# A change to a kernel

A Trainium2 kernel in raw Bass. Each change is traced through the code before it is run; then its result is given, and at the end why.

## The kernel

This version passes the check below.

~~~python
import concourse.bass as bass
from concourse import mybir
from contextlib import ExitStack
TILE, TILES, QUADS = 128, 2, 4
ONE_HOT = 11
STEP, ROWS_OF_CHUNK = 13, 9
def dlrm_tower_kernel(nc, dense, ids, ids_hot, tables, tables_hot, w_top1, b_top1, w_top2, b_top2, w_top3, scratch, out):
    fp32 = mybir.dt.float32
    fp32r = mybir.dt.float32r
    i32 = mybir.dt.int32
    ALU = mybir.AluOpType
    ACT = mybir.ActivationFunctionType
    P = 128
    D = dense.shape[0]
    B = dense.shape[1]
    NX = len(tables_hot)
    NV = len(tables)
    F = NV + NX + 1
    J, Q = QUADS, 32
    N = P * TILES
    R = TILES * Q
    U = B // N
    GROUPS = [range(g, min(g + 4, NV)) for g in range(0, NV, 4)]
    NG = len(GROUPS)
    QB = 16
    NP = F * (F - 1) // 2
    ZC = 3
    ZP = NP // ZC
    H1, H2 = w_top1.shape[1], w_top2.shape[1]
    M1, M2 = H1 // P, H2 // P
    V = tables_hot[0].shape[0]
    VC = 8
    VP = V // VC
    VA = VP // 16 * 16
    NC = (NX + 1) // 2
    RS = 3
    FX = F + STEP
    assert STEP * F == NP and ROWS_OF_CHUNK * STEP == ZP and TILES * NG % 2 == 0 and V == VC * VP
    assert M1 == 4 and M2 == 2 and U * N == B and U > 3 and NG == 4
    PIECES = 6
    ctx = ExitStack()
    with ctx:
        def sb_(name, shape, dt=fp32):
            return ctx.enter_context(nc.sbuf_tensor(name, shape, dt))
        def sem(name):
            return ctx.enter_context(nc.semaphore(name))
        idx = sb_("idx", [P, U * TILES, NV], i32)
        emb = [sb_(f"emb{t}", [P, NV + t, D]) for t in range(TILES)]
        embT = sb_("embT", [P, TILES, P * F + 32 - F])
        idx_hot = [sb_(f"idx_hot{s}", [P, 2 * N]) for s in range(RS)]
        row_i = sb_("row_i", [P, 1], i32)
        less_row = sb_("less_row", [P, 1])
        hot = [sb_(f"hot{s}", [VP, VC, N], fp32r) for s in range(2)]
        tab_hi = sb_("tab_hi", [VP, NX, VC, D], fp32r)
        tab_lo = sb_("tab_lo", [VP, NX, VC, D], fp32r)
        denseT = sb_("denseT", [P, J, R])
        dense_hi = sb_("dense_hi", [P, N], fp32r)
        dense_lo = sb_("dense_lo", [P, N], fp32r)
        gram = sb_("gram", [P, F, R])
        pairs = sb_("pairs", [P, ZC, N])
        pairs_hi = sb_("pairs_hi", [ZP + 1, ZC, N], fp32r)
        pairs_lo = sb_("pairs_lo", [ZP + 1, ZC, N], fp32r)
        h_hi = sb_("h_hi", [P, M1, N], fp32r)
        h_lo = sb_("h_lo", [P, M1, N], fp32r)
        h2 = sb_("h2", [P, M2, N])
        y = sb_("y", [P, U * TILES])
        wz_hi = sb_("wz_hi", [ZP + 1, ZC, H1], fp32r)
        wz_lo = sb_("wz_lo", [ZP + 1, ZC, H1], fp32r)
        wd_hi = sb_("wd_hi", [P, H1], fp32r)
        wd_lo = sb_("wd_lo", [P, H1], fp32r)
        w2_hi = sb_("w2_hi", [P, M1, H2], fp32r)
        w2_lo = sb_("w2_lo", [P, M1, H2], fp32r)
        w3 = sb_("w3", [P, M2])
        b2 = sb_("b2", [P, M2])
        ident = sb_("ident", [P, P])
        def flat(ap):
            return ap if len(ap.shape) == 2 else ap.rearrange("p a b -> p (a b)")
        stage = [flat(gram[:, :, :])[:, 0:VC * D], flat(emb[1][:, 0:8, :]), flat(emb[1][:, 8:16, :])]
        STAGE_OF = [0, 1, 2, 0, 1, 2, 0, 2, 0, 2, 0]
        EMB1_FREE = [max(k for k in range(NX) if STAGE_OF[k] == s) + 1 for s in (1, 1, 2, 2)]
        piece = [flat(h2[:, :, :]), flat(pairs[:, :, :])[:, 0:H1]]
        assert VC * D <= F * R and NX <= len(STAGE_OF) and M2 * N == H1 and NV == 15
        def bank(name):
            return ctx.enter_context(nc.psum_tensor(name, [P, 512], fp32))
        tp = [bank(f"tp{i}") for i in range(2)]
        op = [bank(f"op{i}") for i in range(2)]
        gp = [bank(f"gp{i}") for i in range(2)]
        wp = [bank(f"wp{i}") for i in range(2)]
        s_ident = sem("s_ident")
        s_zero = sem("s_zero")
        s_pad = sem("s_pad")
        s_ones = sem("s_ones")
        s_rowi = sem("s_rowi")
        s_less_row = sem("s_less_row")
        s_stage = [sem(f"s_stage{s}") for s in range(3)]
        s_piece = [sem(f"s_piece{s}") for s in range(2)]
        s_sum = sem("s_sum")
        tab_hi_done = sem("tab_hi_done")
        tab_lo_done = sem("tab_lo_done")
        w_hi_done = sem("w_hi_done")
        w_lo_done = sem("w_lo_done")
        s_small = sem("s_small")
        s_idx = sem("s_idx")
        s_dense = sem("s_dense")
        s_emb = [[sem(f"s_emb{t}_{g}") for g in range(NG)] for t in range(TILES)]
        s_idx_hot = [sem(f"s_idx_hot{s}") for s in range(RS)]
        idx_float = sem("idx_float")
        hot_made = sem("hot_made")
        op_full = [sem(f"op_full{b}") for b in range(2)]
        op_free = [sem(f"op_free{b}") for b in range(2)]
        tp_full = [sem(f"tp_full{b}") for b in range(2)]
        tp_free = [sem(f"tp_free{b}") for b in range(2)]
        gp_full = [sem(f"gp_full{b}") for b in range(2)]
        gp_free = [sem(f"gp_free{b}") for b in range(2)]
        s_scratch = sem("s_scratch")
        s_pairs = [sem(f"s_pairs{c}") for c in range(ZC)]
        pairs_hi_done = sem("pairs_hi_done")
        pairs_cut = sem("pairs_cut")
        dense_hi_done = sem("dense_hi_done")
        dense_cut = sem("dense_cut")
        l1_full = sem("l1_full")
        h_hi_done = sem("h_hi_done")
        h_cut = sem("h_cut")
        l2_full = sem("l2_full")
        h2_done = sem("h2_done")
        l3_full = sem("l3_full")
        y_done = sem("y_done")
        s_out = sem("s_out")
        def wait(eng, semaphore, value):
            if value > 0:
                eng.wait_ge(semaphore, value)
        def number(u, t, g):
            return (u * TILES + t) * NG + g
        def wait_of_parity(eng, semaphores, last):
            for b in range(2):
                wait(eng, semaphores[b], (last - b) // 2 + 1)
        T_AFTER = {0: (0, 0), 1: (0, 1), 2: (0, 2), 3: (0, 3), 5: (1, 0), 6: (1, 1), 7: (1, 2), 8: (1, 3)}
        T_FIRST = {1: [(0, 0)], 3: [(0, 1)], 5: [(0, 2)], 7: [(0, 3)], 8: [(1, 0)], 10: [(1, 1), (1, 2), (1, 3)]}
        FLOAT_AFTER = {1: 2, 3: 3, 5: 4, 7: 5}
        PIECE_AFTER = {1: 0, 2: 1, 3: 2, 4: 3, 5: 4, 6: 5}
        PAIRS_AFTER, PAIRS_AFTER_FIRST = 7, 10
        assert NC == 6 and NC % RS == 0
        block = ctx.enter_context(nc.Block())
        @block.sync
        def _(sp):
            def load_chunk(m):
                v, c = m // NC, m % NC
                if v == U:
                    return
                if m >= RS:
                    old = m - RS
                    sp.wait_ge(hot_made, old // NC * NX + min(old % NC * 2 + 2, NX))
                width = N * min(2, NX - 2 * c)
                sp.dma_start(idx_hot[m % RS][:, 0:width].bitcast(i32),
                             ids_hot[v:v + 1, 2 * c * N:2 * c * N + width].to_broadcast([P, width])
                             ).then_inc(s_idx_hot[m % RS], 16)
            def load_table(k):
                s = STAGE_OF[k]
                wait(sp, tab_lo_done, max([i + 1 for i in range(k) if STAGE_OF[i] == s], default=0))
                rows = tables_hot[k].rearrange("(p c) d -> p (c d)", c=VC)
                for part in (slice(0, VA), slice(VA, VP)):
                    sp.dma_start(stage[s][part, :], rows[part, :]).then_inc(s_stage[s], 16)
            def load_piece(i):
                if i >= 2:
                    sp.wait_ge(w_lo_done, i - 1)
                if i < ZC:
                    sp.dma_start(piece[i % 2][0:ZP, :], w_top1[D + i * ZP:D + (i + 1) * ZP, :]).then_inc(s_piece[i % 2], 16)
                    if i == ZC - 1:
                        sp.dma_start(piece[i % 2][ZP:ZP + 1, :], b_top1).then_inc(s_piece[i % 2], 16)
                elif i < ZC + 2:
                    k = 2 * (i - ZC)
                    sp.dma_start(piece[i % 2].rearrange("p (k n) -> p k n", n=H2),
                                 w_top2[k * P:(k + 2) * P, :].rearrange("(k p) n -> p k n", p=P)).then_inc(s_piece[i % 2], 16)
                else:
                    sp.dma_start(piece[1], w_top1[D + NP:, :]).then_inc(s_piece[1], 16)
                    sp.wait_ge(w_lo_done, i)
                    sp.dma_start(piece[0], w_top1[0:D, :]).then_inc(s_piece[0], 16)
            def load_dense(u):
                if u:
                    sp.wait_ge(dense_cut, u)
                    sp.wait_ge(tp_free[0], number(u - 1, 1, 0) // 2 + 1)
                sp.dma_start(flat(denseT[:, :, :]), dense[:, u * N:(u + 1) * N]).then_inc(s_dense, 16)
            def write_gram(u):
                for b in range(2):
                    sp.wait_ge(gp_free[b], (u + 1) * TILES)
                if u:
                    for c in range(ZC):
                        sp.wait_ge(s_pairs[c], u * ROWS_OF_CHUNK * 16)
                sp.dma_start(scratch[:, 0:F, :], gram[:, :, :]).then_inc(s_scratch, 16)
                sp.dma_start(scratch[:, F:FX, :], gram[:, 0:STEP, :]).then_inc(s_scratch, 16)
            def read_pairs(u):
                wait(sp, pairs_cut, u)
                sp.wait_ge(s_scratch, (u + 1) * 32)
                for f in range(F):
                    c, at = f // ROWS_OF_CHUNK, f % ROWS_OF_CHUNK * STEP
                    sp.dma_start(pairs[at:at + STEP, c, :].rearrange("p (j r) -> p j r", r=R),
                                 scratch.rearrange("(j f) g r -> f g j r", f=32)[f, f + 1:f + 1 + STEP, :, :]
                                 ).then_inc(s_pairs[c], 16)
            sp.dma_start(flat(idx[:, :, :]), ids).then_inc(s_idx, 16)
            load_chunk(0)
            load_table(0)
            load_table(1)
            load_chunk(1)
            load_table(2)
            load_dense(0)
            load_chunk(2)
            for k in range(3, NX):
                load_table(k)
                if k in (4, 6, 8):
                    load_chunk(k // 2 + 1)
            load_piece(0)
            load_piece(1)
            sp.dma_start(w3[:, :], w_top3).then_inc(s_small, 16)
            sp.dma_start(b2[:, :], b_top2).then_inc(s_small, 16)
            for m in range(NC, NC + RS):
                load_chunk(m)
            for u in range(U):
                if u + 1 < U:
                    load_chunk((u + 1) * NC + 3)
                    load_dense(u + 1)
                write_gram(u)
                if u == 0:
                    load_piece(2)
                    load_piece(3)
                    load_chunk(NC + 4)
                    load_piece(4)
                    load_piece(5)
                    load_chunk(NC + 5)
                    sp.wait_ge(w_lo_done, PIECES)
                    sp.wait_ge(s_ones, 1)
                read_pairs(u)
                if u + 1 < U:
                    if u:
                        load_chunk((u + 1) * NC + 4)
                        load_chunk((u + 1) * NC + 5)
                    for c in range(3):
                        load_chunk((u + 2) * NC + c)
        @block.gpsimd
        def _(pool):
            nc.gpsimd.memset(ident[:, :], 0.0).then_inc(s_zero, 1)
            nc.gpsimd.iota(row_i[:, :], [[1, 1]], base=0, channel_multiplier=VC).then_inc(s_rowi, 1)
            nc.gpsimd.memset(embT[:, :, P * F:], 0.0).then_inc(s_pad, 1)
            pool.wait_ge(s_zero, 1)
            nc.gpsimd.affine_select(out=ident[:, :], in_=ident[:, :], compare_op=ALU.not_equal, fill=1.0,
                                    base=0, pattern=[[-1, P]], channel_multiplier=1).then_inc(s_ident, 1)
            pool.wait_ge(s_idx, 16)
            for u in range(U):
                for t in range(TILES):
                    for g, vectors in enumerate(GROUPS):
                        if u:
                            n = number(u - 1, t, g)
                            pool.wait_ge(tp_full[n % 2], n // 2 + 1)
                        elif t == 1:
                            pool.wait_ge(tab_lo_done, EMB1_FREE[g])
                        for f in vectors:
                            nc.gpsimd.indirect_dma_start(
                                emb[t][:, f, :], None, tables[f],
                                bass.IndirectOffsetOnAxis(ap=idx[:, u * TILES + t, f:f + 1], axis=0),
                            ).then_inc(s_emb[t][g], 16)
        def piece_of(i):
            if i < ZC:
                rows = ZP + (i == ZC - 1)
                return piece[i % 2][0:rows, :], wz_hi[0:rows, i, :], wz_lo[0:rows, i, :]
            if i < ZC + 2:
                ks = slice(2 * (i - ZC), 2 * (i - ZC) + 2)
                return piece[i % 2], flat(w2_hi[:, ks, :]), flat(w2_lo[:, ks, :])
            return piece[0], wd_hi[:, :], wd_lo[:, :]
        PIECE_COMES = [[(0, 16)], [(1, 16)], [(0, 48)], [(1, 32)], [(0, 64)], [(1, 48), (0, 80)]]
        @block.vector
        def _(dve):
            def make_hot(v, k):
                n = v * NX + k
                if v == U:
                    return
                m = v * NC + k // 2
                if n >= 2:
                    dve.wait_ge(op_full[n % 2], (n - 2) // 2 + 1)
                dve.wait_ge(idx_float, m + 1)
                ids_of = idx_hot[m % RS][0:VP, k % 2 * N:(k % 2 + 1) * N]
                for c in range(VC):
                    last = nc.vector.tensor_scalar(hot[n % 2][:, c, :], ids_of, float(c), None, ALU.is_equal)
                last.then_inc(hot_made, 1)
            def cut_table(k):
                dve.wait_ge(tab_hi_done, k + 1)
                nc.vector.tensor_tensor(flat(tab_lo[:, k, :, :]), stage[STAGE_OF[k]][0:VP, :],
                                        flat(tab_hi[:, k, :, :]).bitcast(fp32), ALU.subtract).then_inc(tab_lo_done, 1)
            def cut_piece(i):
                src, hi, lo = piece_of(i)
                if i == PIECES - 1:
                    for s, come in PIECE_COMES[i]:
                        dve.wait_ge(s_piece[s], come)
                    nc.vector.tensor_tensor(piece[0], piece[0], piece[1], ALU.add).then_inc(s_sum, 1)
                dve.wait_ge(w_hi_done, i + 1)
                nc.vector.tensor_tensor(lo, src, hi.bitcast(fp32), ALU.subtract).then_inc(w_lo_done, 1)
            def cut_h(u, a):
                dve.wait_ge(h_hi_done, 2 * u + a + 1)
                half = slice(2 * a, 2 * a + 2)
                nc.vector.scalar_tensor_tensor(flat(h_lo[:, half, :]), wp[a][:, :], 0.0, flat(h_hi[:, half, :]).bitcast(fp32),
                                               ALU.max, ALU.subtract).then_inc(h_cut, 1)
            def cut_dense(u):
                dve.wait_ge(s_dense, 16 * (u + 1))
                wait(dve, l1_full, 2 * u)
                src = flat(denseT[:, :, :])
                nc.vector.tensor_copy(dense_hi[:, :], src).then_inc(dense_hi_done, 1)
                dve.wait_ge(dense_hi_done, u + 1)
                nc.vector.tensor_tensor(dense_lo[:, :], src, dense_hi[:, :].bitcast(fp32), ALU.subtract).then_inc(dense_cut, 1)
            def cut_pairs(u):
                dve.wait_ge(pairs_hi_done, u + 1)
                nc.vector.tensor_tensor(flat(pairs_lo[:, :, :]), flat(pairs[0:ZP + 1, :, :]),
                                        flat(pairs_hi[:, :, :]).bitcast(fp32), ALU.subtract).then_inc(pairs_cut, 1)
            nc.vector.memset(pairs[96:P, ZC - 1, :], 1.0).then_inc(s_ones, 1)
            for k in range(NX):
                cut_table(k)
                make_hot(0, k)
            make_hot(1, 0)
            make_hot(1, 1)
            for u in range(U):
                if u:
                    cut_h(u - 1, 0)
                    cut_h(u - 1, 1)
                cut_dense(u)
                if u + 1 == U:
                    cut_pairs(u)
                    break
                for k in range(NX):
                    if k + 2 < NX:
                        make_hot(u + 1, k + 2)
                    else:
                        make_hot(u + 2, k + 2 - NX)
                    if u == 0 and k in PIECE_AFTER:
                        cut_piece(PIECE_AFTER[k])
                    if k == (PAIRS_AFTER if u else PAIRS_AFTER_FIRST):
                        cut_pairs(u)
            cut_h(U - 1, 0)
            cut_h(U - 1, 1)
        @block.scalar
        def _(act):
            def copy(dst, src):
                return nc.scalar.activation(dst, src, ACT.Copy)
            def to_float(m):
                if m >= U * NC:
                    return
                act.wait_ge(s_idx_hot[m % RS], 16 * (m // RS + 1))
                width = N * min(2, NX - 2 * (m % NC))
                ids_of = idx_hot[m % RS][0:VP, 0:width]
                nc.scalar.activation(ids_of, ids_of.bitcast(i32), ACT.Identity, bias=less_row[0:VP, :]).then_inc(idx_float, 1)
            def cut_table(k):
                s = STAGE_OF[k]
                act.wait_ge(s_stage[s], 32 * len([i for i in range(k + 1) if STAGE_OF[i] == s]))
                copy(flat(tab_hi[:, k, :, :]), stage[s][0:VP, :]).then_inc(tab_hi_done, 1)
            def cut_piece(i):
                src, hi, _ = piece_of(i)
                if i == PIECES - 1:
                    act.wait_ge(s_sum, 1)
                else:
                    for s, come in PIECE_COMES[i]:
                        act.wait_ge(s_piece[s], come)
                copy(hi, src).then_inc(w_hi_done, 1)
            def looked_up(v, k):
                n = v * NX + k
                act.wait_ge(op_full[n % 2], n // 2 + 1)
                copy(embT[:, :, 0:P * F].rearrange("p t (b f) -> p t b f", f=F)[:, :, :, NV + 1 + k],
                     op[n % 2][:, 0:N].rearrange("p (t b) -> p t b", b=P)).then_inc(op_free[n % 2], 1)
            def turned(u, t, g):
                vectors = GROUPS[g]
                n = number(u, t, g)
                of_b = embT[:, t, 0:P * F].rearrange("p (b f) -> p f b", f=F)
                if g == 0:
                    act.wait_ge(s_dense, 16 * (u + 1))
                    copy(of_b[:, 0, :].rearrange("p (j q) -> p j q", q=Q), denseT[:, :, t * Q:(t + 1) * Q])
                act.wait_ge(tp_full[n % 2], n // 2 + 1)
                copy(of_b[:, 1 + vectors[0]:2 + vectors[-1], :],
                     tp[n % 2][:, 0:len(vectors) * P].rearrange("p (f b) -> p f b", b=P)).then_inc(tp_free[n % 2], 1)
            def gram_out(u, t, b):
                if u and t == 0 and b == 0:
                    act.wait_ge(s_scratch, u * 32)
                act.wait_ge(gp_full[b], u * TILES + t + 1)
                at = t * Q + b * QB
                copy(gram[:, :, at:at + QB].rearrange("p f r -> p r f"),
                     gp[b][:, 0:QB * F].rearrange("p (q f) -> p q f", f=F)).then_inc(gp_free[b], 1)
            def cut_pairs(u):
                for c in range(ZC):
                    act.wait_ge(s_pairs[c], (u + 1) * ROWS_OF_CHUNK * 16)
                wait(act, l1_full, 2 * u)
                copy(flat(pairs_hi[:, :, :]), flat(pairs[0:ZP + 1, :, :])).then_inc(pairs_hi_done, 1)
            def hidden_1(u, a):
                act.wait_ge(l1_full, 2 * u + a + 1)
                half = slice(2 * a, 2 * a + 2)
                nc.scalar.activation(flat(h_hi[:, half, :]), wp[a][:, :], ACT.Relu).then_inc(h_hi_done, 1)
            def hidden_2(u):
                act.wait_ge(l2_full, u + 1)
                for a in range(M2):
                    nc.scalar.activation(h2[:, a, :], wp[0][:, a * N:(a + 1) * N], ACT.Relu, bias=b2[:, a:a + 1]
                                         ).then_inc(h2_done, 1)
            def result(u):
                act.wait_ge(l3_full, u + 1)
                copy(y[:, u * TILES:(u + 1) * TILES], wp[1][:, 0:TILES]).then_inc(y_done, 1)
            act.wait_ge(s_rowi, 1)
            nc.scalar.activation(less_row[:, :], row_i[:, 0:1], ACT.Identity, scale=-1.0).then_inc(s_less_row, 1)
            act.wait_ge(s_less_row, 1)
            to_float(0)
            for k in range(NX + 1):
                if k < NX:
                    cut_table(k)
                if k % 2 == 0 and k // 2 + 1 < NC:
                    to_float(k // 2 + 1)
                if k:
                    looked_up(0, k - 1)
                    for t, g in T_FIRST.get(k - 1, ()):
                        turned(0, t, g)
            to_float(NC)
            act.wait_ge(s_small, 32)
            for u in range(U):
                gram_out(u, 0, 0)
                if u:
                    hidden_1(u - 1, 0)
                gram_out(u, 0, 1)
                if u:
                    hidden_1(u - 1, 1)
                gram_out(u, 1, 0)
                if u:
                    hidden_2(u - 1)
                gram_out(u, 1, 1)
                if u + 1 == U:
                    result(u - 1)
                    cut_pairs(u)
                    break
                to_float((u + 1) * NC + 1)
                for k in range(NX):
                    looked_up(u + 1, k)
                    if k in T_AFTER:
                        turned(u + 1, *T_AFTER[k])
                    if k in FLOAT_AFTER:
                        to_float((u + 1) * NC + FLOAT_AFTER[k])
                    elif k == NX - 2:
                        to_float((u + 2) * NC)
                    if u == 0 and k in PIECE_AFTER:
                        cut_piece(PIECE_AFTER[k])
                    if k == (PAIRS_AFTER if u else PAIRS_AFTER_FIRST):
                        cut_pairs(u)
                if u:
                    result(u - 1)
            hidden_1(U - 1, 0)
            hidden_1(U - 1, 1)
            hidden_2(U - 1)
            result(U - 1)
            act.wait_ge(y_done, U)
            act.dma_start(out, y[:, :]).then_inc(s_out, 16)
            act.wait_ge(s_out, 16)
        @block.tensor
        def _(pe):
            def look_up(v, k):
                n = v * NX + k
                pe.wait_ge(hot_made, n + 1)
                wait(pe, op_free[n % 2], (n - 2) // 2 + 1)
                if v == 0:
                    pe.wait_ge(tab_lo_done, k + 1)
                for c in range(VC):
                    for part_of in (tab_hi, tab_lo):
                        last = nc.tensor.matmul(op[n % 2][:, 0:N], part_of[:, k, c, :], hot[n % 2][:, c, :],
                                                start=(c == 0 and part_of is tab_hi),
                                                stop=(c == VC - 1 and part_of is tab_lo))
                last.then_inc(op_full[n % 2], 1)
            def products(o, terms):
                all_ = [m for w_hi, w_lo, x_hi, x_lo in terms for m in ((w_hi, x_hi), (w_hi, x_lo), (w_lo, x_hi))]
                for i, (w, x) in enumerate(all_):
                    last = nc.tensor.matmul(o, w, x, start=(i == 0), stop=(i == len(all_) - 1))
                return last
            def turn(u, t, g):
                vectors = GROUPS[g]
                n = number(u, t, g)
                pe.wait_ge(s_emb[t][g], (u + 1) * 16 * len(vectors))
                wait(pe, tp_free[n % 2], n // 2)
                for i, f in enumerate(vectors):
                    last = nc.tensor.transpose(tp[n % 2][:, i * P:(i + 1) * P], emb[t][:, f, :], ident[:, :])
                last.then_inc(tp_full[n % 2], 1)
            def grams(u, t, b):
                if b == 0:
                    wait_of_parity(pe, tp_free, number(u, t, NG - 1))
                    wait_of_parity(pe, op_free, (u + 1) * NX - 1)
                wait(pe, gp_free[b], u * TILES + t)
                for q in range(QB):
                    for j in range(J):
                        at = (j * Q + b * QB + q) * F
                        last = nc.tensor.matmul(gp[b][32 * j:32 * j + 32, q * F:(q + 1) * F],
                                                embT[:, t, at:at + 32], embT[:, t, at:at + F], start=True, stop=True)
                last.then_inc(gp_full[b], 1)
            def layer_1(u, a):
                if a == 0:
                    pe.wait_ge(w_lo_done, PIECES)
                    pe.wait_ge(dense_cut, u + 1)
                    pe.wait_ge(pairs_cut, u + 1)
                    wait(pe, h2_done, u * M2)
                else:
                    wait(pe, y_done, u)
                for i in range(2):
                    cols = slice((2 * a + i) * P, (2 * a + i + 1) * P)
                    terms = [(wd_hi[:, cols], wd_lo[:, cols], dense_hi[:, :], dense_lo[:, :])]
                    for c in range(ZC):
                        rows = slice(0, ZP + (c == ZC - 1))
                        terms.append((wz_hi[rows, c, cols], wz_lo[rows, c, cols], pairs_hi[rows, c, :], pairs_lo[rows, c, :]))
                    last = products(wp[a][:, i * N:(i + 1) * N], terms)
                last.then_inc(l1_full, 1)
            def layer_2(u):
                pe.wait_ge(h_cut, 2 * u + 2)
                for a in range(M2):
                    cols = slice(a * P, (a + 1) * P)
                    last = products(wp[0][:, a * N:(a + 1) * N], [(w2_hi[:, k, cols], w2_lo[:, k, cols], h_hi[:, k, :], h_lo[:, k, :])
                                                                  for k in range(M1)])
                last.then_inc(l2_full, 1)
            def layer_3(u):
                pe.wait_ge(s_small, 32)
                pe.wait_ge(h2_done, (u + 1) * M2)
                for i in range(TILES):
                    for k in range(M2):
                        last = nc.tensor.matmul(wp[1][:, i:i + 1], h2[:, k, i * P:(i + 1) * P], w3[:, k:k + 1],
                                                start=(k == 0), stop=(k == M2 - 1))
                last.then_inc(l3_full, 1)
            pe.wait_ge(s_ident, 1)
            pe.wait_ge(s_pad, 1)
            for k in range(NX):
                look_up(0, k)
                for t, g in T_FIRST.get(k, ()):
                    turn(0, t, g)
            for u in range(U):
                grams(u, 0, 0)
                if u:
                    layer_1(u - 1, 0)
                grams(u, 0, 1)
                if u:
                    layer_1(u - 1, 1)
                grams(u, 1, 0)
                if u:
                    layer_2(u - 1)
                grams(u, 1, 1)
                if u + 1 == U:
                    layer_3(u - 1)
                    break
                for k in range(NX):
                    look_up(u + 1, k)
                    if k in T_AFTER:
                        turn(u + 1, *T_AFTER[k])
                if u:
                    layer_3(u - 1)
            layer_1(U - 1, 0)
            layer_1(U - 1, 1)
            layer_2(U - 1)
            layer_3(U - 1)
def in_tiles(a):
    q = TILE // QUADS
    a = a.reshape(a.shape[0] // (TILE * TILES), QUADS, TILES, q, a.shape[1])
    return a.transpose(0, 2, 1, 3, 4).reshape(-1, a.shape[4])
def kernel(**inputs):
    import numpy as np
    import concourse.bacc as bacc
    from concourse.bass_utils import run_bass_kernel_spmd
    nc = bacc.Bacc("TRN2", target_bir_lowering=False, num_devices=1)
    arrays = {}
    def feed(name, a):
        a = np.ascontiguousarray(a)
        arrays[f"in_{name}"] = a
        return nc.dram_tensor(f"in_{name}", a.shape, mybir.dt.from_np(a.dtype), kind="ExternalInput").ap()
    n_tables = inputs["ids"].shape[1]
    by_size = sorted(range(n_tables), key=lambda i: inputs[f"tbl_{i}"].shape[0])
    one_hot = sorted(by_size[:ONE_HOT])
    gathered = [i for i in range(n_tables) if i not in one_hot]
    order = [0] + [i + 1 for i in gathered + one_hot]
    n_vectors, width = n_tables + 1, inputs["r_dense_output"].shape[1]
    row_of, row = {}, width
    for f in range(n_vectors):
        for g in range(f + 1, n_vectors):
            row_of[f, g] = row
            row += 1
    pair_rows = []
    for f in range(n_vectors):
        for step in range(1, STEP + 1):
            a, b = order[f], order[(f + step) % n_vectors]
            pair_rows.append(row_of[min(a, b), max(a, b)])
    w_top1 = np.asarray(inputs["W_top1"])
    w_top1 = w_top1[list(range(width)) + pair_rows + list(range(row, w_top1.shape[0]))]
    ids_rows = in_tiles(np.asarray(inputs["ids"]))
    unit = TILE * TILES
    ids_hot = ids_rows[:, one_hot].reshape(-1, unit, ONE_HOT).transpose(0, 2, 1).reshape(-1, ONE_HOT * unit)
    ids_of = ids_rows[:, gathered].reshape(-1, TILE, len(gathered)).transpose(1, 0, 2).reshape(TILE, -1)
    by_partition = [np.asarray(inputs[n]).reshape(-1, TILE).T for n in ("b_top2", "W_top3")]
    dense = feed("dense", np.asarray(inputs["r_dense_output"]).T)
    ids = feed("ids", ids_of)
    hot = feed("ids_hot", ids_hot)
    tables = [feed(f"tbl_{i}", np.asarray(inputs[f"tbl_{i}"])) for i in gathered]
    tables_hot = [feed(f"tbl_{i}", np.asarray(inputs[f"tbl_{i}"])) for i in one_hot]
    w1 = feed("W_top1", w_top1)
    w2 = feed("W_top2", np.asarray(inputs["W_top2"]))
    b1 = feed("b_top1", np.asarray(inputs["b_top1"]).reshape(1, -1))
    b2, w3 = (feed(n, a) for n, a in zip(("b_top2", "W_top3"), by_partition))
    scratch = nc.dram_tensor("scratch", (TILE, n_vectors + STEP, TILES * TILE // QUADS), mybir.dt.float32).ap()
    out = nc.dram_tensor("out_y", (TILE, dense.shape[1] // TILE), mybir.dt.float32, kind="ExternalOutput").ap()
    dlrm_tower_kernel(nc, dense, ids, hot, tables, tables_hot, w1, b1, w2, b2, w3, scratch, out)
    r = run_bass_kernel_spmd(nc, [arrays], core_ids=[0])
    return np.ascontiguousarray(r.results[0]["out_y"].T).reshape(-1, 1)
~~~

## The check

Each version is built for the chip and then run in the instruction-level simulator with its race detector on. The run must end, and the outputs must be finite and agree with the reference within bounds. A version can fail by a data race, a semaphore race, a deadlock, NaN or inf, wrong values, a read of memory that it has not written, or a refusal by the build. The simulator fills memory that was never written with NaN and refuses most reads of bytes that still belong to an earlier tile.

## Change 1, to the kernel above

~~~diff
--- before.py
+++ after.py
@@ -2,8 +2,8 @@
 from concourse import mybir
 from contextlib import ExitStack
 TILE, TILES, QUADS = 128, 2, 4
-ONE_HOT = 11
-STEP, ROWS_OF_CHUNK = 13, 9
+ONE_HOT = 10
+STEP = 13
 def dlrm_tower_kernel(nc, dense, ids, ids_hot, tables, tables_hot, w_top1, b_top1, w_top2, b_top2, w_top3, scratch, out):
     fp32 = mybir.dt.float32
     fp32r = mybir.dt.float32r
@@ -33,11 +33,18 @@
     VP = V // VC
     VA = VP // 16 * 16
     NC = (NX + 1) // 2
-    RS = 3
     FX = F + STEP
-    assert STEP * F == NP and ROWS_OF_CHUNK * STEP == ZP and TILES * NG % 2 == 0 and V == VC * VP
+    assert STEP * F == NP and ZC * ZP == NP and TILES * NG % 2 == 0 and V == VC * VP
     assert M1 == 4 and M2 == 2 and U * N == B and U > 3 and NG == 4
     PIECES = 6
+    READS = []
+    for step in range(1, STEP + 1):
+        row = (step - 1) * F
+        while row < step * F:
+            stop = min(step * F, (row // ZP + 1) * ZP)
+            READS.append((step, row - (step - 1) * F, stop - row, row // ZP, row % ZP))
+            row = stop
+    READS_OF = [len([1 for r in READS if r[3] == c]) for c in range(ZC)]
     ctx = ExitStack()
     with ctx:
         def sb_(name, shape, dt=fp32):
@@ -45,9 +52,9 @@
         def sem(name):
             return ctx.enter_context(nc.semaphore(name))
         idx = sb_("idx", [P, U * TILES, NV], i32)
-        emb = [sb_(f"emb{t}", [P, NV + t, D]) for t in range(TILES)]
+        emb = [sb_(f"emb{t}", [P, NV, D]) for t in range(TILES)]
         embT = sb_("embT", [P, TILES, P * F + 32 - F])
-        idx_hot = [sb_(f"idx_hot{s}", [P, 2 * N]) for s in range(RS)]
+        idx_hot = [sb_(f"idx_hot{s}", [P, 2 * N]) for s in range(NC)]
         row_i = sb_("row_i", [P, 1], i32)
         less_row = sb_("less_row", [P, 1])
         hot = [sb_(f"hot{s}", [VP, VC, N], fp32r) for s in range(2)]
@@ -57,12 +64,14 @@
         dense_hi = sb_("dense_hi", [P, N], fp32r)
         dense_lo = sb_("dense_lo", [P, N], fp32r)
         gram = sb_("gram", [P, F, R])
-        pairs = sb_("pairs", [P, ZC, N])
+        spare = sb_("spare", [P, ZC * N + M2 * N])
+        pairs = spare[:, 0:ZC * N].rearrange("p (c n) -> p c n", n=N)
+        h2 = spare[:, ZC * N:].rearrange("p (m n) -> p m n", n=N)
+        more = sb_("more", [P, H1])
         pairs_hi = sb_("pairs_hi", [ZP + 1, ZC, N], fp32r)
         pairs_lo = sb_("pairs_lo", [ZP + 1, ZC, N], fp32r)
         h_hi = sb_("h_hi", [P, M1, N], fp32r)
         h_lo = sb_("h_lo", [P, M1, N], fp32r)
-        h2 = sb_("h2", [P, M2, N])
         y = sb_("y", [P, U * TILES])
         wz_hi = sb_("wz_hi", [ZP + 1, ZC, H1], fp32r)
         wz_lo = sb_("wz_lo", [ZP + 1, ZC, H1], fp32r)
@@ -75,11 +84,13 @@
         ident = sb_("ident", [P, P])
         def flat(ap):
             return ap if len(ap.shape) == 2 else ap.rearrange("p a b -> p (a b)")
-        stage = [flat(gram[:, :, :])[:, 0:VC * D], flat(emb[1][:, 0:8, :]), flat(emb[1][:, 8:16, :])]
-        STAGE_OF = [0, 1, 2, 0, 1, 2, 0, 2, 0, 2, 0]
+        stage = [flat(gram[:, :, :])[:, 0:VC * D], flat(emb[1][:, 0:8, :]), flat(emb[1][:, 8:16, :]), spare[:, 0:VC * D]]
+        STAGE_OF = [0, 1, 2, 3, 1, 0, 2, 3, 0, 3]
         EMB1_FREE = [max(k for k in range(NX) if STAGE_OF[k] == s) + 1 for s in (1, 1, 2, 2)]
-        piece = [flat(h2[:, :, :]), flat(pairs[:, :, :])[:, 0:H1]]
-        assert VC * D <= F * R and NX <= len(STAGE_OF) and M2 * N == H1 and NV == 15
+        piece = [flat(h2), flat(pairs)[:, 0:H1], more[:, :]]
+        PIECE_AT = [0, 1, 2, 0, 2, 0]
+        TAIL_AT = 2
+        assert VC * D <= F * R and NX == len(STAGE_OF) and M2 * N == H1 and NV == 16
         def bank(name):
             return ctx.enter_context(nc.psum_tensor(name, [P, 512], fp32))
         tp = [bank(f"tp{i}") for i in range(2)]
@@ -92,8 +103,8 @@
         s_ones = sem("s_ones")
         s_rowi = sem("s_rowi")
         s_less_row = sem("s_less_row")
-        s_stage = [sem(f"s_stage{s}") for s in range(3)]
-        s_piece = [sem(f"s_piece{s}") for s in range(2)]
+        s_stage = [sem(f"s_stage{s}") for s in range(4)]
+        s_piece = [sem(f"s_piece{i}") for i in range(PIECES)]
         s_sum = sem("s_sum")
         tab_hi_done = sem("tab_hi_done")
         tab_lo_done = sem("tab_lo_done")
@@ -103,7 +114,7 @@
         s_idx = sem("s_idx")
         s_dense = sem("s_dense")
         s_emb = [[sem(f"s_emb{t}_{g}") for g in range(NG)] for t in range(TILES)]
-        s_idx_hot = [sem(f"s_idx_hot{s}") for s in range(RS)]
+        s_idx_hot = [sem(f"s_idx_hot{s}") for s in range(NC)]
         idx_float = sem("idx_float")
         hot_made = sem("hot_made")
         op_full = [sem(f"op_full{b}") for b in range(2)]
@@ -134,26 +145,28 @@
         def wait_of_parity(eng, semaphores, last):
             for b in range(2):
                 wait(eng, semaphores[b], (last - b) // 2 + 1)
-        T_AFTER = {0: (0, 0), 1: (0, 1), 2: (0, 2), 3: (0, 3), 5: (1, 0), 6: (1, 1), 7: (1, 2), 8: (1, 3)}
-        T_FIRST = {1: [(0, 0)], 3: [(0, 1)], 5: [(0, 2)], 7: [(0, 3)], 8: [(1, 0)], 10: [(1, 1), (1, 2), (1, 3)]}
-        FLOAT_AFTER = {1: 2, 3: 3, 5: 4, 7: 5}
-        PIECE_AFTER = {1: 0, 2: 1, 3: 2, 4: 3, 5: 4, 6: 5}
-        PAIRS_AFTER, PAIRS_AFTER_FIRST = 7, 10
-        assert NC == 6 and NC % RS == 0
+        def read_step(eng, read):
+            step, f, n, c, at = read
+            eng.dma_start(pairs[at:at + n, c, :].rearrange("p (j r) -> p j r", r=R),
+                          bass.AP(scratch.tensor, (f * FX + f + step) * R, [[(FX + 1) * R, n], [32 * FX * R, J], [1, R]])
+                          ).then_inc(s_pairs[c], 16)
+        T_AFTER = {0: (0, 0), 1: (0, 1), 2: (0, 2), 3: (0, 3), 4: (1, 0), 5: (1, 1), 6: (1, 2), 7: (1, 3)}
+        T_FIRST = {1: [(0, 0)], 3: [(0, 1)], 5: [(0, 2)], 7: [(0, 3)], 8: [(1, 0)], 9: [(1, 1), (1, 2), (1, 3)]}
+        FLOAT_AFTER = {1: 2, 3: 3, 5: 4}
+        PIECE_AFTER = {0: 2, 1: 3, 2: 4, 3: 5}
+        PAIRS_AFTER = 7
+        assert NC == 5
         block = ctx.enter_context(nc.Block())
         @block.sync
         def _(sp):
-            def load_chunk(m):
-                v, c = m // NC, m % NC
-                if v == U:
+            def load_chunk(v, c):
+                if v >= U:
                     return
-                if m >= RS:
-                    old = m - RS
-                    sp.wait_ge(hot_made, old // NC * NX + min(old % NC * 2 + 2, NX))
-                width = N * min(2, NX - 2 * c)
-                sp.dma_start(idx_hot[m % RS][:, 0:width].bitcast(i32),
-                             ids_hot[v:v + 1, 2 * c * N:2 * c * N + width].to_broadcast([P, width])
-                             ).then_inc(s_idx_hot[m % RS], 16)
+                if v:
+                    sp.wait_ge(hot_made, (v - 1) * NX + 2 * c + 2)
+                sp.dma_start(idx_hot[c][:, :].bitcast(i32),
+                             ids_hot[v:v + 1, 2 * c * N:2 * (c + 1) * N].to_broadcast([P, 2 * N])
+                             ).then_inc(s_idx_hot[c], 16)
             def load_table(k):
                 s = STAGE_OF[k]
                 wait(sp, tab_lo_done, max([i + 1 for i in range(k) if STAGE_OF[i] == s], default=0))
@@ -161,20 +174,20 @@
                 for part in (slice(0, VA), slice(VA, VP)):
                     sp.dma_start(stage[s][part, :], rows[part, :]).then_inc(s_stage[s], 16)
             def load_piece(i):
-                if i >= 2:
-                    sp.wait_ge(w_lo_done, i - 1)
+                to = piece[PIECE_AT[i]]
+                if i >= 3:
+                    sp.wait_ge(w_lo_done, [0, 0, 0, 1, 3, 5][i])
                 if i < ZC:
-                    sp.dma_start(piece[i % 2][0:ZP, :], w_top1[D + i * ZP:D + (i + 1) * ZP, :]).then_inc(s_piece[i % 2], 16)
+                    sp.dma_start(to[0:ZP, :], w_top1[D + i * ZP:D + (i + 1) * ZP, :]).then_inc(s_piece[i], 16)
                     if i == ZC - 1:
-                        sp.dma_start(piece[i % 2][ZP:ZP + 1, :], b_top1).then_inc(s_piece[i % 2], 16)
+                        sp.dma_start(to[ZP:ZP + 1, :], b_top1).then_inc(s_piece[i], 16)
                 elif i < ZC + 2:
                     k = 2 * (i - ZC)
-                    sp.dma_start(piece[i % 2].rearrange("p (k n) -> p k n", n=H2),
-                                 w_top2[k * P:(k + 2) * P, :].rearrange("(k p) n -> p k n", p=P)).then_inc(s_piece[i % 2], 16)
+                    sp.dma_start(to.rearrange("p (k n) -> p k n", n=H2),
+                                 w_top2[k * P:(k + 2) * P, :].rearrange("(k p) n -> p k n", p=P)).then_inc(s_piece[i], 16)
                 else:
-                    sp.dma_start(piece[1], w_top1[D + NP:, :]).then_inc(s_piece[1], 16)
-                    sp.wait_ge(w_lo_done, i)
-                    sp.dma_start(piece[0], w_top1[0:D, :]).then_inc(s_piece[0], 16)
+                    sp.dma_start(to, w_top1[0:D, :]).then_inc(s_piece[i], 16)
+                    sp.dma_start(piece[TAIL_AT], w_top1[D + NP:, :]).then_inc(s_piece[i], 16)
             def load_dense(u):
                 if u:
                     sp.wait_ge(dense_cut, u)
@@ -185,56 +198,56 @@
                     sp.wait_ge(gp_free[b], (u + 1) * TILES)
                 if u:
                     for c in range(ZC):
-                        sp.wait_ge(s_pairs[c], u * ROWS_OF_CHUNK * 16)
+                        sp.wait_ge(s_pairs[c], u * READS_OF[c] * 16)
                 sp.dma_start(scratch[:, 0:F, :], gram[:, :, :]).then_inc(s_scratch, 16)
                 sp.dma_start(scratch[:, F:FX, :], gram[:, 0:STEP, :]).then_inc(s_scratch, 16)
             def read_pairs(u):
                 wait(sp, pairs_cut, u)
                 sp.wait_ge(s_scratch, (u + 1) * 32)
-                for f in range(F):
-                    c, at = f // ROWS_OF_CHUNK, f % ROWS_OF_CHUNK * STEP
-                    sp.dma_start(pairs[at:at + STEP, c, :].rearrange("p (j r) -> p j r", r=R),
-                                 scratch.rearrange("(j f) g r -> f g j r", f=32)[f, f + 1:f + 1 + STEP, :, :]
-                                 ).then_inc(s_pairs[c], 16)
+                for read in READS:
+                    if u + 1 < U or read[3] < ZC - 1:
+                        read_step(sp, read)
             sp.dma_start(flat(idx[:, :, :]), ids).then_inc(s_idx, 16)
-            load_chunk(0)
+            load_chunk(0, 0)
             load_table(0)
             load_table(1)
-            load_chunk(1)
+            load_chunk(0, 1)
             load_table(2)
             load_dense(0)
-            load_chunk(2)
-            for k in range(3, NX):
-                load_table(k)
-                if k in (4, 6, 8):
-                    load_chunk(k // 2 + 1)
+            load_table(3)
+            load_chunk(0, 2)
+            load_table(4)
+            load_table(5)
+            load_chunk(0, 3)
+            load_table(6)
+            load_table(7)
+            load_chunk(0, 4)
+            load_table(8)
+            load_table(9)
+            load_chunk(1, 0)
+            load_piece(2)
+            sp.wait_ge(tab_lo_done, NX)
             load_piece(0)
             load_piece(1)
             sp.dma_start(w3[:, :], w_top3).then_inc(s_small, 16)
             sp.dma_start(b2[:, :], b_top2).then_inc(s_small, 16)
-            for m in range(NC, NC + RS):
-                load_chunk(m)
+            for c in range(1, NC):
+                load_chunk(1, c)
             for u in range(U):
+                load_chunk(u + 2, 0)
                 if u + 1 < U:
-                    load_chunk((u + 1) * NC + 3)
                     load_dense(u + 1)
                 write_gram(u)
                 if u == 0:
-                    load_piece(2)
                     load_piece(3)
-                    load_chunk(NC + 4)
                     load_piece(4)
-                    load_piece(5)
-                    load_chunk(NC + 5)
-                    sp.wait_ge(w_lo_done, PIECES)
+                    sp.wait_ge(w_lo_done, 2)
                     sp.wait_ge(s_ones, 1)
                 read_pairs(u)
-                if u + 1 < U:
-                    if u:
-                        load_chunk((u + 1) * NC + 4)
-                        load_chunk((u + 1) * NC + 5)
-                    for c in range(3):
-                        load_chunk((u + 2) * NC + c)
+                if u == 0:
+                    load_piece(5)
+                for c in range(1, NC):
+                    load_chunk(u + 2, c)
         @block.gpsimd
         def _(pool):
             nc.gpsimd.memset(ident[:, :], 0.0).then_inc(s_zero, 1)
@@ -258,25 +271,25 @@
                                 bass.IndirectOffsetOnAxis(ap=idx[:, u * TILES + t, f:f + 1], axis=0),
                             ).then_inc(s_emb[t][g], 16)
         def piece_of(i):
+            src = piece[PIECE_AT[i]]
             if i < ZC:
                 rows = ZP + (i == ZC - 1)
-                return piece[i % 2][0:rows, :], wz_hi[0:rows, i, :], wz_lo[0:rows, i, :]
+                return src[0:rows, :], wz_hi[0:rows, i, :], wz_lo[0:rows, i, :]
             if i < ZC + 2:
                 ks = slice(2 * (i - ZC), 2 * (i - ZC) + 2)
-                return piece[i % 2], flat(w2_hi[:, ks, :]), flat(w2_lo[:, ks, :])
-            return piece[0], wd_hi[:, :], wd_lo[:, :]
-        PIECE_COMES = [[(0, 16)], [(1, 16)], [(0, 48)], [(1, 32)], [(0, 64)], [(1, 48), (0, 80)]]
+                return src, flat(w2_hi[:, ks, :]), flat(w2_lo[:, ks, :])
+            return src, wd_hi[:, :], wd_lo[:, :]
+        PIECE_COMES = [16, 16, 32, 16, 16, 32]
         @block.vector
         def _(dve):
             def make_hot(v, k):
                 n = v * NX + k
                 if v == U:
                     return
-                m = v * NC + k // 2
                 if n >= 2:
                     dve.wait_ge(op_full[n % 2], (n - 2) // 2 + 1)
-                dve.wait_ge(idx_float, m + 1)
-                ids_of = idx_hot[m % RS][0:VP, k % 2 * N:(k % 2 + 1) * N]
+                dve.wait_ge(idx_float, v * NC + k // 2 + 1)
+                ids_of = idx_hot[k // 2][0:VP, k % 2 * N:(k % 2 + 1) * N]
                 for c in range(VC):
                     last = nc.vector.tensor_scalar(hot[n % 2][:, c, :], ids_of, float(c), None, ALU.is_equal)
                 last.then_inc(hot_made, 1)
@@ -287,9 +300,8 @@
             def cut_piece(i):
                 src, hi, lo = piece_of(i)
                 if i == PIECES - 1:
-                    for s, come in PIECE_COMES[i]:
-                        dve.wait_ge(s_piece[s], come)
-                    nc.vector.tensor_tensor(piece[0], piece[0], piece[1], ALU.add).then_inc(s_sum, 1)
+                    dve.wait_ge(s_piece[i], PIECE_COMES[i])
+                    nc.vector.tensor_tensor(src, src, piece[TAIL_AT], ALU.add).then_inc(s_sum, 1)
                 dve.wait_ge(w_hi_done, i + 1)
                 nc.vector.tensor_tensor(lo, src, hi.bitcast(fp32), ALU.subtract).then_inc(w_lo_done, 1)
             def cut_h(u, a):
@@ -308,12 +320,14 @@
                 dve.wait_ge(pairs_hi_done, u + 1)
                 nc.vector.tensor_tensor(flat(pairs_lo[:, :, :]), flat(pairs[0:ZP + 1, :, :]),
                                         flat(pairs_hi[:, :, :]).bitcast(fp32), ALU.subtract).then_inc(pairs_cut, 1)
-            nc.vector.memset(pairs[96:P, ZC - 1, :], 1.0).then_inc(s_ones, 1)
             for k in range(NX):
                 cut_table(k)
                 make_hot(0, k)
+            nc.vector.memset(pairs[96:P, ZC - 1, :], 1.0).then_inc(s_ones, 1)
             make_hot(1, 0)
             make_hot(1, 1)
+            for i in range(2):
+                cut_piece(i)
             for u in range(U):
                 if u:
                     cut_h(u - 1, 0)
@@ -329,7 +343,7 @@
                         make_hot(u + 2, k + 2 - NX)
                     if u == 0 and k in PIECE_AFTER:
                         cut_piece(PIECE_AFTER[k])
-                    if k == (PAIRS_AFTER if u else PAIRS_AFTER_FIRST):
+                    if k == PAIRS_AFTER:
                         cut_pairs(u)
             cut_h(U - 1, 0)
             cut_h(U - 1, 1)
@@ -337,12 +351,11 @@
         def _(act):
             def copy(dst, src):
                 return nc.scalar.activation(dst, src, ACT.Copy)
-            def to_float(m):
-                if m >= U * NC:
+            def to_float(v, c):
+                if v == U:
                     return
-                act.wait_ge(s_idx_hot[m % RS], 16 * (m // RS + 1))
-                width = N * min(2, NX - 2 * (m % NC))
-                ids_of = idx_hot[m % RS][0:VP, 0:width]
+                act.wait_ge(s_idx_hot[c], 16 * (v + 1))
+                ids_of = idx_hot[c][0:VP, :]
                 nc.scalar.activation(ids_of, ids_of.bitcast(i32), ACT.Identity, bias=less_row[0:VP, :]).then_inc(idx_float, 1)
             def cut_table(k):
                 s = STAGE_OF[k]
@@ -353,8 +366,7 @@
                 if i == PIECES - 1:
                     act.wait_ge(s_sum, 1)
                 else:
-                    for s, come in PIECE_COMES[i]:
-                        act.wait_ge(s_piece[s], come)
+                    act.wait_ge(s_piece[i], PIECE_COMES[i])
                 copy(hi, src).then_inc(w_hi_done, 1)
             def looked_up(v, k):
                 n = v * NX + k
@@ -380,7 +392,7 @@
                      gp[b][:, 0:QB * F].rearrange("p (q f) -> p q f", f=F)).then_inc(gp_free[b], 1)
             def cut_pairs(u):
                 for c in range(ZC):
-                    act.wait_ge(s_pairs[c], (u + 1) * ROWS_OF_CHUNK * 16)
+                    act.wait_ge(s_pairs[c], (u + 1) * READS_OF[c] * 16)
                 wait(act, l1_full, 2 * u)
                 copy(flat(pairs_hi[:, :, :]), flat(pairs[0:ZP + 1, :, :])).then_inc(pairs_hi_done, 1)
             def hidden_1(u, a):
@@ -398,45 +410,60 @@
             act.wait_ge(s_rowi, 1)
             nc.scalar.activation(less_row[:, :], row_i[:, 0:1], ACT.Identity, scale=-1.0).then_inc(s_less_row, 1)
             act.wait_ge(s_less_row, 1)
-            to_float(0)
+            to_float(0, 0)
             for k in range(NX + 1):
                 if k < NX:
                     cut_table(k)
                 if k % 2 == 0 and k // 2 + 1 < NC:
-                    to_float(k // 2 + 1)
+                    to_float(0, k // 2 + 1)
                 if k:
                     looked_up(0, k - 1)
                     for t, g in T_FIRST.get(k - 1, ()):
                         turned(0, t, g)
-            to_float(NC)
+            to_float(1, 0)
             act.wait_ge(s_small, 32)
             for u in range(U):
-                gram_out(u, 0, 0)
-                if u:
+                if u + 1 == U:
+                    for t in range(TILES):
+                        for b in range(2):
+                            gram_out(u, t, b)
                     hidden_1(u - 1, 0)
-                gram_out(u, 0, 1)
-                if u:
                     hidden_1(u - 1, 1)
-                gram_out(u, 1, 0)
-                if u:
+                    act.wait_ge(s_scratch, (u + 1) * 32)
+                    act.wait_ge(pairs_cut, u)
+                    for read in READS:
+                        if read[3] == ZC - 1:
+                            read_step(act, read)
                     hidden_2(u - 1)
-                gram_out(u, 1, 1)
-                if u + 1 == U:
                     result(u - 1)
                     cut_pairs(u)
                     break
-                to_float((u + 1) * NC + 1)
+                gram_out(u, 0, 0)
+                if u:
+                    hidden_1(u - 1, 0)
+                gram_out(u, 0, 1)
+                if u:
+                    hidden_1(u - 1, 1)
+                else:
+                    cut_piece(0)
+                gram_out(u, 1, 0)
+                if u:
+                    hidden_2(u - 1)
+                else:
+                    cut_piece(1)
+                gram_out(u, 1, 1)
+                to_float(u + 1, 1)
                 for k in range(NX):
                     looked_up(u + 1, k)
                     if k in T_AFTER:
                         turned(u + 1, *T_AFTER[k])
                     if k in FLOAT_AFTER:
-                        to_float((u + 1) * NC + FLOAT_AFTER[k])
-                    elif k == NX - 2:
-                        to_float((u + 2) * NC)
+                        to_float(u + 1, FLOAT_AFTER[k])
+                    elif k == NX - 3:
+                        to_float(u + 2, 0)
                     if u == 0 and k in PIECE_AFTER:
                         cut_piece(PIECE_AFTER[k])
-                    if k == (PAIRS_AFTER if u else PAIRS_AFTER_FIRST):
+                    if k == PAIRS_AFTER:
                         cut_pairs(u)
                 if u:
                     result(u - 1)
@@ -523,6 +550,15 @@
                 for t, g in T_FIRST.get(k, ()):
                     turn(0, t, g)
             for u in range(U):
+                if u + 1 == U:
+                    for t in range(TILES):
+                        for b in range(2):
+                            grams(u, t, b)
+                    layer_1(u - 1, 0)
+                    layer_1(u - 1, 1)
+                    layer_2(u - 1)
+                    layer_3(u - 1)
+                    break
                 grams(u, 0, 0)
                 if u:
                     layer_1(u - 1, 0)
@@ -533,9 +569,6 @@
                 if u:
                     layer_2(u - 1)
                 grams(u, 1, 1)
-                if u + 1 == U:
-                    layer_3(u - 1)
-                    break
                 for k in range(NX):
                     look_up(u + 1, k)
                     if k in T_AFTER:
@@ -572,8 +605,8 @@
             row_of[f, g] = row
             row += 1
     pair_rows = []
-    for f in range(n_vectors):
-        for step in range(1, STEP + 1):
+    for step in range(1, STEP + 1):
+        for f in range(n_vectors):
             a, b = order[f], order[(f + step) % n_vectors]
             pair_rows.append(row_of[min(a, b), max(a, b)])
     w_top1 = np.asarray(inputs["W_top1"])
~~~

### Trace

1. The hunks in order.
   - Constants: `ONE_HOT` 10, so NX=10, NV=16, F=27, NP=351, ZP=117, NC=5. `READS` and `READS_OF` are new.
   - Buffers: `emb` is [P,16,D] twice, there are five `idx_hot`, `spare` holds `pairs` and `h2`, and `more` is new. There are four stages, three piece places, and one `s_piece` per piece.
   - `read_step` uses a hand-built AP, and the `T_*`, `FLOAT_AFTER` and `PIECE_AFTER` tables change.
   - SP: chunks by (v,c), new load order, last unit's chunk 2 left to ACT.
   - DVE: the memset of ones moves after the tables, and pieces 0 and 1 are cut before the loop.
   - ACT and PE: the last unit's order changes, and ACT issues DMAs.
   - Host: `pair_rows` becomes step-major.

2. Space. `emb0` adds 512 B per partition, `idx_hot` 4096, `more` 2048 and `idx` 8U. The two tables give back 8192. Net is -1536+8U bytes, so growth is small at most.

3. `READS` by hand. Steps 1-4 are rows 0-107 of chunk 0. Step 5 splits into (f=0, n=9, c=0, at=108) and (f=9, n=18, c=1, at=0). Steps 6-8 start at 18, 45 and 72. Step 9 gives (0,18,1,99) and (18,9,2,0). Steps 10-13 start at 9, 36, 63 and 90, ending at 117. `READS_OF` is [5,5,5].

4. Does the AP hit the right scratch words? The wanted element is partition 32j+f, row f+step, column r: ((32j+f)*40+f+step)*64+r. Base `(f * FX + f + step) * R`, steps 41*64, 32*40*64 and 1 give exactly that. The largest row is 26+13=39, below 40. Rows 27-39 hold `gram[:, 0:STEP]`, the wrap. Both sides are [n,4,64], the partition is dim 0 on the SBUF side, and the host's rows run step outer, f inner. They agree.

5. Table stages. `STAGE_OF`=[0,1,2,3,1,0,2,3,0,3]. Reloads wait for `tab_lo_done` at 2, 1, 3, 4, 6 and 8 for tables 4 to 9, each being the previous tenant plus one. Does ACT starve? At k=9 it needs table 9, hence DVE's `cut_table(7)`, which follows `make_hot(0,6)` and so look_up(0,4), whose bank needs looked_up(0,2). ACT has then done up to looked_up(0,7). `to_float(0,4)` at k=6 needs the chunk behind table 7, hence 4, already reachable. `EMB1_FREE`=[5,5,7,7] covers tables 4 and 6 in `emb[1]`, vectors 0-7 and 8-15.

6. `spare` overlaps. Stage 3 is columns 0-1023, piece 1 is 0-511, ones are 512-767, piece 0 is 768-1279. `load_piece(0)` and (1) follow `sp.wait_ge(tab_lo_done, NX)`. The memset follows DVE's own `cut_table(9)`, itself behind ACT's `tab_hi_done`, so no stage read or DMA is open. It touches neither piece. `read_pairs(0)` waits for `w_lo_done` 2 and `s_ones`.

7. Who writes row 117 of pairs chunks 0 and 1, which `cut_pairs` reads through `pairs[0:ZP + 1, :, :]`? Full-height pieces 3 and 5 used to land there, and piece 1 now covers rows 0-116 only. Stage 3 writes rows 0 to VP-1 over columns 0-1023, so row 117 is written when VP is at least 118. V is not printed. `VA` is the multiple of 16 below VP and the second slice must not be empty, and VC=8 fits tables of about 1000 rows, VP=125. Those values are finite, and the matmuls for chunks 0 and 1 take rows 0-116. The bias row of chunk 2 is ones. This depends on V only.

8. Pieces. Piece 3 reuses h2 after 1, piece 4 reuses `more` after 3, and piece 5 and its tail wait for 5, covering pieces 3 and 4. Order on ACT and DVE is 0 to 5. Does SP deadlock at piece 4? `w_lo_done` 3 needs DVE's `make_hot(1,2)`: idx_float 7 from `to_float(1,1)`, whose chunk was issued before the loop, and look_up(1,0). ACT's turned(1,0,0) needs `s_dense` 32, issued earlier in SP's same pass. Piece 5 needs `cut_piece(4)` at k=2; `make_hot(1,4)` needs idx_float 8 from ACT k=1. No step needs SP's later work. ACT at k=3 waits for `s_sum`, which DVE posts once piece 5 lands.

9. Does `load_dense(1)` hang? It needs `dense_cut` 1, behind DVE's cut_piece(0) and (1), behind ACT's gram_outs and `s_piece[0]`, `s_piece[1]`, issued earlier, with `s_small` too. It closes.

10. Chunks. Load (u+2,0) waits for (u+1)*10+2, made in the previous pass at k=8 and 9 (for u=0: 12, before the loop). `to_float(1,0)` needs count 32 on `s_idx_hot[0]`, issued behind hot_made 2. Chunk c=4 waits for (u+1)*10+10, made at DVE k=7. Floats run (v,0) to (v,4) in order: `make_hot(v,8)` at k=6 wants 5v+5, and ACT posts it at k=5. For v>=U every load returns.

11. Units by hand on tp. Turns n=8u..8u+7 fall after k=0..7 on PE and ACT alike; first pass 1,3,5,7,8,9,9,9. Three turns after k=9 use banks 1,0,1 and wait for frees ACT posts in the same order.

12. Last unit. ACT drains four grams before hidden_1, and PE issues four grams before layer_1, so the orders match; gp bank 0 reuse waits for `gp_free[0]` at 2(U-1)+1. ACT then waits for `s_scratch` U*32, needing gp frees and the earlier units' `s_pairs` counts, and `pairs_cut` U-1, set in the previous pass. Those waits cover the old reads of chunk 2, including both cutting engines' reads, and the ones memset by DVE order. Can SP's wait on `s_pairs[2]` at (U-1)*80 be met by ACT's increments? That wait precedes the scratch write that ACT waits for, so no. `cut_pairs` wants U*80: 5 more reads from ACT. `hidden_2` writes columns 768 up, apart from the reads. layer_1(U-1) waits for h2_done and y_done as ACT posts them.

13. h2 against piece 5: layer_1(0) waits for `w_lo_done` 6, before any hidden_2. Gram rewrites still wait for `s_scratch`.

14. Weighing. The riskiest new access is ACT's DMA into pairs chunk 2 in the last unit, closed by `act.wait_ge(pairs_cut, u)` and the scratch wait. The residue is row 117 of chunks 0 and 1, which rests on VP. The forecast is a pass.

Verdict before the run: it passes the check (chance of passing: 85 in 100).

### Result

The version failed with a data race.

~~~text
RaceCondition: Single-core race (core 0)
WRITE(spare) without proper synchronization with prior op READ(spare) which is DVE instruction #82, but this WRITE is only synchronized with DVE instructions through #72.
Prior Instruction I-1322 : DVE TensorTensor wait:S[tab_hi_done]>=10 out=[dt.float32r@tab_lo_set+9216:[[10240, 125], [1, 1024]]] in=[dt.float32@spare_set:[[1280, 125], [1, 1024]], dt.float32@tab_hi_set+9216:[[10240, 125], [1, 1024]]] op=AluOpType.subtract  update:S[tab_lo_done]++1
Current Instruction I-1333 : DVE Memset out=[dt.float32@spare_set+123392:[[1280, 32], [1, 256]]] mode=Const constant=1065353216  update:S[s_ones]++1
~~~

## Trying a fix

The memset of ones, I-1333, writes `spare` rows 96-127, columns 512-767. DVE instruction #82 reads rows 0-124, columns 0-1023. It is `cut_table(9)`: each table makes one subtract and eight compares, so table 9 starts at 9*9+1. Step 6 took program order for completion. The last wait in `make_hot(0, 9)` that confirms DVE work is `op_full` for lookup 7, which vouches only for compares through 9*8 = #72. The new `spare[:, 0:VC * D]` stage and the memset moved behind the tables set this off. The repair must supply the completion of #82, which `tab_lo_done` at NX does. Moving the memset back would let table loads overwrite the ones. Later rewrites of `spare` by DMA wait on `tab_lo_done` or `w_lo_done`.

~~~diff
--- before.py
+++ after.py
@@ -324,4 +324,5 @@
                 cut_table(k)
                 make_hot(0, k)
+            dve.wait_ge(tab_lo_done, NX)
             nc.vector.memset(pairs[96:P, ZC - 1, :], 1.0).then_inc(s_ones, 1)
             make_hot(1, 0)
~~~

The tenth increment of `tab_lo_done` belongs to #82 itself, so the memset comes after every stage read. The increment is issued before the wait and depends on nothing behind it, so no deadlock arises and no count changes. The message's 125 rows also cover row 117 of chunks 0 and 1. What remains is a fault hidden later, in the piece reuse or in the last unit's reads from ACT; their recounted waits close, so a pass is likely. Chance of passing: 86 in 100.

The patched version passed the check.

The run confirms that awaiting `tab_lo_done` at NX closes the reported race and that nothing else fails; it was not run on a chip. The patch supplies the missing order and changes nothing else in the program. Placing the memset behind `cut_piece(1)` looks ordered too, but was not tried. "Later rewrites of `spare` by DMA wait on `tab_lo_done` or `w_lo_done`" is incomplete: from unit 1, `read_pairs` waits for `pairs_cut`.

## Why change 1 failed

By the message, the checker does not take program order on DVE as ordering a write after a read. Before the change `pairs` was a tensor of its own and the memset stood first on DVE. For a chip, the Trainium skill's VectorE page describes a pipe drain after every operation but adds that a next operation that is not held starts earlier; its TensorE page calls the VectorE queue strict FIFO. Eight `tensor_scalar` instructions lie between. The page's stale cases are reads after writes, gone with one intervening operation. So likely only the checker objects; not run on a chip. If so, the added wait satisfies the checker and mends nothing that a chip would have met.

The trace in hindsight. Step 6 had the right pair and dismissed it: "The memset follows DVE's own `cut_table(9)`, itself behind ACT's `tab_hi_done`, so no stage read or DMA is open." `tab_hi_done` 10 covers ACT's copy and the table's DMAs, not the subtract that follows it. The step cited `sp.wait_ge(tab_lo_done, NX)`, but that orders SP's piece loads and not DVE. The printed `cut_dense`, with `dve.wait_ge(dense_hi_done, u + 1)` between two DVE instructions, shows the kernel waiting on its own engine.

Step 12's "the ones memset by DVE order" is not the same mistake. There ACT awaits `pairs_cut`, posted by a DVE instruction after the memset, and the message counts such a wait as covering the DVE instructions up to that one. SP also awaits `s_ones` before the first `read_pairs`. The patched version passed with both left as they were.

Step 7's guess of VP=125 agrees with the 125 partitions in the message. The other counts, `READS_OF`, the stage waits and the byte sum, hold on recount.

To carry over. When a change lays a buffer over a staging area or moves a memset behind its last reader, find the wait that proves that reader finished, even on the same engine. For this checker, where the reader is a compute instruction, its completion semaphore, or that of a later compute instruction on its engine, must be awaited before the write, directly or through another engine, or an explicit drain of that engine must come between.
